# A change to a kernel

A Trainium2 kernel in Tile for eight cores. Each change is traced through the code before it is run; then its result is given, and at the end why.

## The inputs

From the reference program:

~~~python
kernel_name = 'mk_prb_d1_jaxref_r2_9d93a5'
~~~

The reference program's inputs, by name, type and shape, before any split over the cores:

~~~text
L0_attn_x: bfloat16 [2, 4096, 512]
L0_attn_A_ssm: bfloat16 [512, 16]
L0_attn_B_ssm: bfloat16 [512, 16]
L0_attn_C_ssm: bfloat16 [512, 16]
L0_attn_D_ssm: bfloat16 [512]
L0_attn_scale1: bfloat16 [512]
L0_attn_scale2: bfloat16 [512]
L0_attn_w1: bfloat16 [512, 2048]
L0_attn_b1: bfloat16 [2048]
L0_attn_w2: bfloat16 [2048, 512]
L0_attn_b2: bfloat16 [512]
L0_ffn_w_gate: bfloat16 [1408, 512]
L0_ffn_w_up: bfloat16 [1408, 512]
L0_ffn_w_down: bfloat16 [512, 1408]
~~~

## The kernel

This version passes the check below. Lines that stand in the diff are not repeated here, as marked.

~~~python
# ... lines 1 to 3 stand in the diff
from concourse.libnrt import (
    PhysicalAddress,
    get_dma_mask_from_physical,
    logical_to_physical_core_id,
)
BF = mybir.dt.bfloat16
F32 = mybir.dt.float32
U16 = mybir.dt.uint16
ALU = mybir.AluOpType
AF = mybir.ActivationFunctionType
AX = mybir.AxisListType.X
ET = mybir.EngineType
ALL = [list(range(8))]
def input_shard_spec():
    all8 = ("core_a", "core_b", "hbm")
    return {
        "L0_attn_x": ("core_a", ("core_b", "hbm"), None),
        "L0_attn_A_ssm": (all8, None),
        "L0_attn_B_ssm": (all8, None),
        "L0_attn_C_ssm": (all8, None),
        "L0_attn_D_ssm": (all8,),
        "L0_attn_scale1": (all8,),
        "L0_ffn_w_gate": ("core_a", ("core_b", "hbm")),
        "L0_ffn_w_up": ("core_a", ("core_b", "hbm")),
        "L0_ffn_w_down": (all8, None),
    }
def _consts():
    eye = np.eye(128, dtype=np.float32)
    mats = np.zeros((128, 128 + 128 + 8 + 512), np.float32)
    mats[:, 0:128] = eye
    mats[:, 128:256] = eye[::-1]
    for p in range(128):
# ... lines 36 to 50 stand in the diff
    ins = {k: full(v) for k, v in ins.items()}
    outs = [full(o) for o in outs]
    V, S, G, PE = nc.vector, nc.scalar, nc.gpsimd, nc.tensor
    x_d = ins["L0_attn_x"][0]
    out = outs[0].rearrange("b s d -> (b s) d")
    mats_np, f_np = _consts()
    mats_d = nc.inline_tensor(mats_np)
    f_d = nc.inline_tensor(f_np)
    kr_d = nc.dram_tensor("kr_d", [256, 64], BF)
    land = nc.dram_tensor("land_d", [8, 8, 128, 512], BF)
    from contextlib import ExitStack
# ... lines 62 to 355 stand in the diff
                phys = lambda k: logical_to_physical_core_id(arm.logical - rank + k, node, trn_type="TRN2")
                if rank:
                    root = phys(0)
                    pa = PhysicalAddress.from_phys(root)
                    cc.remote_dma(land[c, rank], o[:], remote_sem=cc.sems[c], pid=pa.pnc, routing_id=pa.rid, dma_engine_mask=get_dma_mask_from_physical(arm.pa.phys, root))
                else:
                    if c == 0:
                        cc.wait_entry_barrier(synchronizes=[land[:]])
                    tot = sum(bin(get_dma_mask_from_physical(phys(k), arm.pa.phys)).count("1") for k in range(1, 8))
                    cc.wait_inc(cc.sems[c], tot, acquire=[land[c]])
# ... lines 366 to 388 stand in the diff
~~~

## The check

Each version is built for the chip and then run in the instruction-level simulator with its race detector on. The run must end, and the outputs must be finite and agree with the reference within bounds. A version can fail by a data race, a semaphore race, a deadlock, NaN or inf, wrong values, a read of memory that it has not written, or a refusal by the build. The simulator fills memory that was never written with NaN and refuses most reads of bytes that still belong to an earlier tile. Tile gives a tile its slot at its first write; tiles of one tag take their slots in the order in which the code first writes them, while other ready work may be reordered; a deadlock over slots is found when the kernel is built.

## Change 1, to the kernel above

~~~diff
--- before.py
+++ after.py
@@ -1,3 +1,4 @@
+import ml_dtypes
 import numpy as np
 import concourse.bass as bass
 from concourse import mybir
@@ -36,15 +37,20 @@
         mats[p, 256 + p // 16] = 1.0
         for m in range(8):
             mats[p, 264 + m * 64:264 + (m + 1) * 64] = 1.0 if m == p // 16 else 0.0
-    f = np.zeros((128, 8 + 128 + 129 + 128), np.float32)
+    f = np.zeros((128, 20 + 128 + 129 + 128), np.float32)
     f[:, 0] = -np.arange(128)
-    f[:, 1] = 1e-5
-    f[:, 2] = 1e-6
+    f[:, 2:4] = -1.0 / 512
+    f[:, 4:6] = 1.0 / 512
+    f[:, 6:8] = 1e-5
+    f[:, 8:10] = 1e-6
+    f[:, 10:14] = -0.5
+    f[:, 14] = -1.0
+    f[:, 15] = 1.0
     dt = np.exp(np.linspace(np.log(0.001), np.log(0.1), 16)).astype(np.float32)
-    f[:, 8:136] = np.tile(dt, 8)[None]
-    f[:, 136:265] = -np.arange(129, dtype=np.float32)[None]
-    f[:, 265:393] = eye
-    return mats, f
+    f[:, 20:148] = np.tile(dt, 8)[None]
+    f[:, 148:277] = -np.arange(129, dtype=np.float32)[None]
+    f[:, 277:405] = eye
+    return mats.astype(ml_dtypes.bfloat16), f
 def kernel(tc, ins, outs):
     nc = tc.nc
     full = lambda t: t[tuple(slice(None) for _ in t.shape)]
@@ -62,294 +68,331 @@
     with ExitStack() as es:
         P = es.enter_context(tc.sbuf_pool(name="main", bufs=1))
         ps = es.enter_context(tc.psum_pool(name="ps", bufs=1))
+        es.enter_context(tc.manual_schedule(engines={ET.PE, ET.DVE, ET.Activation, ET.Pool, ET.SP}))
         def psum(tag, shape, dt=F32):
             bufs = {"gu": 4, "tp": 2, "mm": 2}[tag]
             return ps.tile(shape, dt, tag=tag, name=tag, bufs=bufs)
-        def T(shape, dt=BF, name=None, pool=None, **kw):
-            return (pool or P).tile(shape, dt, name=name, **kw)
-        wraw = T([88, 2, 8, 128], name="wraw")
-        nc.sync.dma_start(out=wraw[:, 0], in_=ins["L0_ffn_w_gate"].rearrange("(p n) h -> p n h", n=8))
-        nc.scalar.dma_start(out=wraw[:, 1], in_=ins["L0_ffn_w_up"].rearrange("(p n) h -> p n h", n=8))
+        def T(shape, dt=BF, name=None, tag=None, bufs=1):
+            return P.tile(shape, dt, name=name, tag=tag or name, bufs=bufs)
+        TT, TS = V.tensor_tensor, V.tensor_scalar
+        GT = G.tensor_tensor
+        act = S.activation
+        wraw = T([88, 2, 2, 4, 128], name="wraw", tag="w1")
+        for a, k in enumerate(("w_gate", "w_up")):
+            (nc.sync, nc.scalar)[a].dma_start(out=wraw[:, :, a], in_=ins[f"L0_ffn_{k}"].rearrange("(u p n) h -> p u n h", u=2, n=4))
         xs = T([128, 8, 512], name="xs")
         xv = x_d.rearrange("(c p) d -> p c d", p=128)
-        nc.sync.dma_start(out=xs[:, 0:4], in_=xv[:, 0:4])
-        nc.scalar.dma_start(out=xs[:, 4:8], in_=xv[:, 4:8])
+        cm = T([128, mats_np.shape[1]], name="cm")
         cf = T([128, f_np.shape[1]], F32, name="cf")
-        nc.sync.dma_start(out=cf[:], in_=f_d[:, :])
-        cm = T([128, mats_np.shape[1]], name="cm")
-        nc.gpsimd.dma_start(out=cm[:], in_=mats_d[:, :])
+        nc.sync.dma_start(out=xs[:, 0:2], in_=xv[:, 0:2])
+        nc.scalar.dma_start(out=cf[:], in_=f_d[:, :])
+        nc.scalar.dma_start(out=cm[:], in_=mats_d[:, :])
+        nc.sync.dma_start(out=xs[:, 2:4], in_=xv[:, 2:4])
+        nc.sync.dma_start(out=xs[:, 4:8], in_=xv[:, 4:8])
         ident, flip, mask8 = cm[:, 0:128], cm[:, 128:256], cm[:, 256:264]
         maskx = cm[:, 264:776]
-        negj, epsln, epsrms = cf[:, 0:1], cf[:, 1:2], cf[:, 2:3]
-        dtr = cf[:, 8:136]
-        iota, idf = cf[:, 136:265], cf[:, 265:393]
+        negj = cf[:, 0:1]
+        cneg, c512, ceps, ceps6, chalf = (cf[:, 2 * i:2 * i + 2] for i in range(1, 6))
+        cm1, c1 = cf[:, 14:15], cf[:, 15:16]
+        dtr = cf[:, 20:148]
+        iota, idf = cf[:, 148:277], cf[:, 277:405]
         abc = T([8, 3, 128], name="abc")
         for i, k in enumerate("ABC"):
-            nc.sync.dma_start(out=abc[:, i], in_=ins[f"L0_attn_{k}_ssm"].rearrange("(g m) n -> g (m n)", m=8))
+            G.dma_start(out=abc[:, i], in_=ins[f"L0_attn_{k}_ssm"].rearrange("(g m) n -> g (m n)", m=8))
         s1g = T([8, 8], name="s1g")
-        nc.sync.dma_start(out=s1g[:], in_=ins["L0_attn_scale1"].rearrange("(g m) -> g m", m=8))
+        G.dma_start(out=s1g[:], in_=ins["L0_attn_scale1"].rearrange("(g m) -> g m", m=8))
         ds = T([1, 2, 64], name="ds")
-        nc.sync.dma_start(out=ds[:, 0], in_=ins["L0_attn_D_ssm"].unsqueeze(0))
-        nc.sync.dma_start(out=ds[:, 1], in_=ins["L0_attn_scale1"].unsqueeze(0))
-        vec20 = T([20, 128], name="vec20")
-        nc.sync.dma_start(out=vec20[0:16, :], in_=ins["L0_attn_b1"].rearrange("(f p) -> f p", p=128))
-        nc.sync.dma_start(out=vec20[16:20, :], in_=ins["L0_attn_scale2"].rearrange("(f p) -> f p", p=128))
-        b2b = T([128, 512], name="b2b")
-        nc.sync.dma_start(out=b2b[:], in_=ins["L0_attn_b2"].unsqueeze(0).broadcast_to([128, 512]))
-        wdraw = T([64, 1408], name="wdraw")
-        nc.sync.dma_start(out=wdraw[:], in_=ins["L0_ffn_w_down"])
-        nhalf = T([128, 8], F32, name="nhalf")
-        G.memset(nhalf[:], -0.5)
-        def scales(amax, np_, n, tag, pool, bufs=1):
-            s = pool.tile([128, n], BF, name=f"s_{tag}", bufs=bufs)
-            r32 = pool.tile([128, n], F32, name=f"r32_{tag}", bufs=bufs)
-            r = pool.tile([128, n], BF, name=f"r_{tag}", bufs=bufs)
-            V.tensor_scalar(s[0:np_], amax, 1.0 / 6.0, 1e-12, op0=ALU.mult, op1=ALU.max)
-            V.reciprocal(r32[0:np_], s[0:np_])
-            V.tensor_copy(r[0:np_], r32[0:np_])
+        G.dma_start(out=ds[:, 0], in_=ins["L0_attn_D_ssm"].unsqueeze(0))
+        G.dma_start(out=ds[:, 1], in_=ins["L0_attn_scale1"].unsqueeze(0))
+        abrd = T([128, 1024], name="abrd", tag="sc0", bufs=2)
+        G.dma_start(out=abrd[:], in_=ins["L0_attn_A_ssm"].rearrange("d n -> (d n)").unsqueeze(0).broadcast_to([128, 1024]))
+        wgu_t = T([128, 2, 8, 704], name="wgu", tag="wgu")
+        wgu = [wgu_t[:, u] for u in range(2)]
+        xnp = T([128, 8, 4, 16, 8], name="xnp")
+        xqT = T([128, 4, 1024], name="xqT")
+        us = T([128, 8, 8, 64], name="us", tag="us")
+        ur = T([128, 8, 512], name="ur", tag="ur")
+        vp = T([128, 8, 8, 128], name="vp", tag="big1")
+        G.memset(vp[:].rearrange("p a b c -> p (a b c)").bitcast(mybir.dt.uint32), 0)
+        D0 = T([128, 8, 2, 32], F32, name="D0", tag="hT7")
+        kr = T([128, 2, 64], name="kr")
+        si = T([128, 8, 2, 32], name="si")
+        G.memset(kr[:, 1], 0.0)
+        G.memset(D0[:], 0.0)
+        G.memset(si[:], 0.0)
+        def scales(amax, np_, n, tag, bufs=1):
+            s = T([128, n], name=f"s_{tag}", bufs=bufs)
+            r = T([128, n], name=f"r_{tag}", bufs=bufs)
+            TS(s[0:np_], amax, 1.0 / 6.0, 1e-12, op0=ALU.mult, op1=ALU.max)
+            with nc.allow_low_precision("block scale reciprocal"):
+                V.reciprocal(r[0:np_], s[0:np_])
             return s, r
-        def round4(xr, m, np_):
-            V.tensor_scalar(m.bitcast(U16), xr.bitcast(U16), 0x7FFF, None, op0=ALU.bitwise_and)
-            V.tensor_scalar(m, m, 64.0, 96.0, op0=ALU.mult, op1=ALU.max)
-            V.tensor_tensor(xr, xr, m, op=ALU.add)
-            V.tensor_tensor(xr, xr, m, op=ALU.subtract)
-        wgu = [T([128, 8, 704], name=f"wgu{u}") for u in range(2)]
-        wd = T([128, 8, 704], name="wd")
-        yr = T([128, 8, 512], name="yr")
-        xn = T([128, 8, 512], name="xn")
-        xqT = T([128, 4, 1024], name="xqT")
-        with tc.sbuf_pool(name="early", bufs=1) as E:
-            wam = T([88, 2, 64], F32, name="wam", pool=E)
-            V.tensor_reduce(wam[:].rearrange("p a b -> p (a b)"), wraw[:].rearrange("p a n (b j) -> p (a n b) j", j=16), axis=AX, op=ALU.max, apply_absolute_value=True)
-            ws, wr = scales(wam[:].rearrange("p a b -> p (a b)"), 88, 128, "w", E)
-            wx = T([88, 2048], name="wx", pool=E)
-            wm = T([88, 2048], name="wm", pool=E)
-            wq = T([88, 2, 8, 128], name="wq", pool=E)
-            V.tensor_tensor(wx[:].rearrange("p (b j) -> p b j", j=16), wraw[:].rearrange("p a n (b j) -> p (a n b) j", j=16), wr[0:88].unsqueeze(2).broadcast_to([88, 128, 16]), op=ALU.mult)
-            round4(wx[:], wm[:], 88)
-            V.tensor_tensor(wq[:].rearrange("p a n (j b) -> p (a n) b j", b=8), wx[:].rearrange("p (a b j) -> p a b j", b=8, j=16), ws[0:88].rearrange("p (a b) -> p a b", b=8).unsqueeze(3).broadcast_to([88, 16, 8, 16]), op=ALU.mult)
-            wT = T([128, 2, 2, 16, 22], name="wT", pool=E)
+        def round4(xr, m):
+            TS(m.bitcast(U16), xr.bitcast(U16), 0x7FFF, None, op0=ALU.bitwise_and)
+            TS(m, m, 64.0, 96.0, op0=ALU.mult, op1=ALU.max)
+            TT(xr, xr, m, op=ALU.add)
+            TT(xr, xr, m, op=ALU.subtract)
+        def gather(dst, src):
+            with tc.collective(replica_groups=ALL, shared_outs=[dst], sems=1) as cc:
+                inc = cc.remote_dma_broadcast_einops(dst, src, remote_sem=cc.sems[0], repeat="R p f -> S p R f")
+                cc.wait_inc(cc.sems[0], inc, acquire=[dst])
+        def exchange(dst, src):
+            with tc.collective(replica_groups=ALL, shared_outs=[dst], sems=1) as cc:
+                inc = cc.remote_dma_broadcast_einops(dst, src, remote_sem=cc.sems[0], rearrange="R p S f -> S p R f")
+                cc.wait_inc(cc.sems[0], inc, acquire=[dst])
+        def w_quant(u):
+            raw = wraw[:, u].rearrange("p a n (b j) -> p (a n b) j", j=16)
+            wam = T([88, 64], F32, name="wam", bufs=2)
+            V.tensor_reduce(wam[:], raw, axis=AX, op=ALU.max, apply_absolute_value=True)
+            s, r = scales(wam[:], 88, 64, "w", 2)
+            wx = T([88, 1024], name="wx", tag="sc0", bufs=2)
+            wm = T([88, 1024], name="wm", tag="sc1", bufs=2)
+            wq = T([88, 1024], name="wq", tag="sc2", bufs=2)
+            TT(wx[:].rearrange("p (b j) -> p b j", j=16), raw, r[0:88].unsqueeze(2).broadcast_to([88, 64, 16]), op=ALU.mult)
+            round4(wx[:], wm[:])
+            TT(wq[:].rearrange("p (c j b) -> p c b j", b=8, j=16), wx[:].rearrange("p (c b j) -> p c b j", b=8, j=16), s[0:88].rearrange("p (c b) -> p c b", b=8).unsqueeze(3).broadcast_to([88, 8, 8, 16]), op=ALU.mult)
+            return wq
+        def w_send(u, wq):
+            wT = T([128, 2, 16, 22], name="wT", tag=("hT3", "hT2")[u])
+            tp = psum("tp", [128, 2, 4, 88], BF)
             for a in range(2):
-                tp = psum("tp", [128, 8, 88], BF)
-                for n in range(8):
-                    PE.transpose(tp[:, n], wq[:, a, n, :], ident[0:88, 0:88])
-                for u in range(2):
-                    S.copy(wT[:, u, a].rearrange("p (jj n) b -> p jj n b", jj=2), tp[:, :, u * 44:(u + 1) * 44].rearrange("p n (b jj) -> p jj n b", jj=2))
-            for u in range(2):
-                with tc.collective(replica_groups=ALL, shared_outs=[wgu[u][:]], sems=1) as cc:
-                    inc = cc.remote_dma_broadcast_einops(wgu[u][:], wT[:, u].rearrange("p a j b -> p (a j b)"), remote_sem=cc.sems[0], repeat="R p f -> S p R f")
-                    cc.wait_inc(cc.sems[0], inc, acquire=[wgu[u][:]])
-            mv = T([128, 8, 2], F32, name="mv", pool=E)
-            st = T([128, 8, 6], F32, name="st", pool=E)
-            rstd = T([128, 8], F32, name="rstd", pool=E)
-            ru = T([128, 8], F32, name="ru", pool=E)
-            tmp8 = T([128, 8], F32, name="tmp8", pool=E)
-            us = T([128, 8, 8, 64], name="us", pool=E)
-            for h in range(2):
-                hs = slice(4 * h, 4 * h + 4)
-                for c in range(4 * h, 4 * h + 4):
-                    V.bn_stats(st[:, c], xs[:, c])
-                    V.bn_aggr(mv[:, c], st[:, c])
-                var = mv[:, hs, 1]
-                V.tensor_scalar(rstd[:, hs], var, 1e-5, None, op0=ALU.add)
-                G.tensor_tensor(rstd[:, hs], rstd[:, hs], nhalf[:, 0:4], op=ALU.pow)
-                V.tensor_tensor(tmp8[:, hs], rstd[:, hs], rstd[:, hs], op=ALU.mult)
-                V.tensor_tensor(tmp8[:, hs], tmp8[:, hs], var, op=ALU.mult)
-                V.tensor_scalar(tmp8[:, hs], tmp8[:, hs], 1e-6, None, op0=ALU.add)
-                G.tensor_tensor(ru[:, hs], tmp8[:, hs], nhalf[:, 0:4], op=ALU.pow)
-                V.tensor_tensor(ru[:, hs], ru[:, hs], rstd[:, hs], op=ALU.mult)
-                for c in range(4 * h, 4 * h + 4):
-                    un = E.tile([128, 512], BF, name="un", bufs=2)
-                    V.tensor_scalar(un[:], xs[:, c], mv[:, c, 0:1], ru[:, c:c + 1], op0=ALU.subtract, op1=ALU.mult)
-                    fp = psum("mm", [128, 512])
-                    PE.matmul(fp[:], flip, un[:], start=True, stop=True)
-                    S.copy(us[:, :, c, :], fp[:].rearrange("p (s m) -> p s m", s=8))
-                    V.tensor_scalar(xn[:, c], xs[:, c], mv[:, c, 0:1], rstd[:, c:c + 1], op0=ALU.subtract, op1=ALU.mult)
-            ur = T([128, 8, 512], name="ur", pool=E)
-            with tc.collective(replica_groups=ALL, shared_outs=[ur[:]], sems=1) as cc:
-                inc = cc.remote_dma_broadcast_einops(ur[:], us[:].rearrange("p s c m -> p s (c m)"), remote_sem=cc.sems[0], rearrange="R p S f -> S p R f")
-                cc.wait_inc(cc.sems[0], inc, acquire=[ur[:]])
-            ea = T([8, 128], F32, name="ea", pool=E)
-            ac = T([8, 2, 128], F32, name="ac", pool=E)
-            om = T([8, 128], F32, name="om", pool=E)
-            rea = T([8, 128], F32, name="rea", pool=E)
-            S.activation(ea[:], abc[:, 0], AF.Exp)
-            V.tensor_tensor(ac[:, 0], ea[:], dtr[0:8], op=ALU.mult)
-            S.activation(om[:], ac[:, 0], AF.Exp, scale=-1.0)
-            V.tensor_scalar(om[:], om[:], -1.0, 1.0, op0=ALU.mult, op1=ALU.add)
-            V.reciprocal(rea[:], ea[:])
-            V.tensor_tensor(om[:], om[:], rea[:], op=ALU.mult)
-            V.tensor_tensor(om[:], om[:], abc[:, 1], op=ALU.mult)
-            V.tensor_tensor(om[:], om[:], abc[:, 2], op=ALU.mult)
-            V.tensor_tensor(ac[:, 1].rearrange("g (m n) -> g m n", n=16), om[:].rearrange("g (m n) -> g m n", n=16), s1g[:].unsqueeze(2).broadcast_to([8, 8, 16]), op=ALU.mult)
-            arow_p = psum("tp", [128, 2, 8])
+                for n in range(4):
+                    PE.transpose(tp[:, a, n], wq[:, (a * 4 + n) * 128:(a * 4 + n + 1) * 128], ident[0:88, 0:88])
+            for a in range(2):
+                S.copy(wT[:, a].rearrange("p (pp n) b -> p n pp b", n=4), tp[:, a].rearrange("p n (b pp) -> p n pp b", pp=4))
+            gather(wgu[u], wT[:].rearrange("p a j b -> p (a j b)"))
+        sx = T([128, 8], F32, name="sx")
+        nm = T([128, 8], F32, name="nm")
+        vs = T([128, 8], F32, name="vs")
+        rstd = T([128, 8], F32, name="rstd")
+        kk = T([128, 8], F32, name="kk")
+        nb = T([128, 8], F32, name="nb")
+        def ln_sum(g):
+            for c in (2 * g, 2 * g + 1):
+                junk = T([128, 512], name="junk", bufs=1)
+                act(junk[:], xs[:, c], AF.Identity, accum_out=sx[:, c:c + 1])
+            q = slice(2 * g, 2 * g + 2)
+            GT(nm[:, q], sx[:, q], cneg, op=ALU.mult)
+        def ln_sq(g):
+            for c in (2 * g, 2 * g + 1):
+                junk = T([128, 512], name="junk", bufs=1)
+                act(junk[:], xs[:, c], AF.Square, bias=nm[:, c:c + 1], accum_out=vs[:, c:c + 1])
+            q = slice(2 * g, 2 * g + 2)
+            GT(vs[:, q], vs[:, q], c512, op=ALU.mult)
+            GT(rstd[:, q], vs[:, q], ceps, op=ALU.add)
+            GT(rstd[:, q], rstd[:, q], chalf, op=ALU.pow)
+            GT(nb[:, q], nm[:, q], rstd[:, q], op=ALU.mult)
+        fks = {}
+        def ln_k(g):
+            q = slice(2 * g, 2 * g + 2)
+            GT(kk[:, q], rstd[:, q], rstd[:, q], op=ALU.mult)
+            GT(kk[:, q], kk[:, q], vs[:, q], op=ALU.mult)
+            GT(kk[:, q], kk[:, q], ceps6, op=ALU.add)
+            GT(kk[:, q], kk[:, q], chalf, op=ALU.pow)
+            for c in (2 * g, 2 * g + 1):
+                fks[c] = T([128, 128], name="fk", bufs=4)
+                GT(fks[c][:], flip, kk[:, c:c + 1].broadcast_to([128, 128]), op=ALU.mult)
+        def ln_xn(g):
+            for c in (2 * g, 2 * g + 1):
+                act(xnp[:, c].rearrange("p k j b -> p k b j"), xs[:, c].rearrange("p (k b j) -> p k b j", b=8, j=16), AF.Identity, bias=nb[:, c:c + 1], scale=rstd[:, c:c + 1])
+        xn_nat = lambda c: xnp[:, c].rearrange("p k j b -> p k b j")
+        def flips(g):
+            for c in (2 * g, 2 * g + 1):
+                fp = psum("mm", [128, 512])
+                PE.matmul(fp[:], fks[c][:], xnp[:, c].rearrange("p k j b -> p (k j b)"), start=True, stop=True)
+                S.copy(us[:, :, c, :].rearrange("p (k s) (b j) -> p k s b j", s=2, j=16), fp[:].rearrange("p (k j s b) -> p k s b j", k=4, j=16, s=2))
+        def x_quant(g):
+            cs = slice(2 * g, 2 * g + 2)
+            xam = T([128, 64], F32, name="xam", bufs=2)
+            V.tensor_reduce(xam[:].rearrange("p (k b) -> p k b", b=8), xnp[:, cs].rearrange("p c k j b -> p (c k) b j"), axis=AX, op=ALU.max, apply_absolute_value=True)
+            s, r = scales(xam[:], 128, 64, "x", 2)
+            xr = T([128, 1024], name="xr", tag="sc0", bufs=2)
+            xm = T([128, 1024], name="xm", tag="sc1", bufs=2)
+            xrv = xr[:].rearrange("p (k j b) -> p k j b", j=16, b=8)
+            bc = lambda t: t[:].rearrange("p (k b) -> p k b", b=8).unsqueeze(2).broadcast_to([128, 8, 16, 8])
+            TT(xrv, xnp[:, cs].rearrange("p c k j b -> p (c k) j b"), bc(r), op=ALU.mult)
+            round4(xr[:], xm[:])
+            TT(xrv, xrv, bc(s), op=ALU.mult)
+            return xr
+        def x_tr(g, xr):
+            tp = psum("tp", [128, 2, 4, 128], BF)
+            for i in range(8):
+                PE.transpose(tp[:, i // 4, i % 4], xr[:, i * 128:(i + 1) * 128], ident)
+            S.copy(xqT[:, :, g * 256:(g + 1) * 256].rearrange("p k (c t) -> p c k t", c=2), tp[:])
+        ea = T([8, 128], F32, name="ea", tag="x1", bufs=4)
+        ac = T([8, 2, 128], F32, name="ac")
+        om = T([8, 128], F32, name="om")
+        rea = T([8, 128], F32, name="rea", tag="x1", bufs=4)
+        arow = T([128, 2, 8], F32, name="arow")
+        dA128 = T([128, 8], F32, name="dA128")
+        mc = T([128, 8, 8], name="mc")
+        dsum = T([1, 64], name="dsum")
+        ek = T([128, 8, 130], name="ek", tag="hT5")
+        abx = T([128, 1024], F32, name="abx", tag="yr")
+        toep = T([128, 128, 64], name="toep", tag="big0")
+        def par_a():
+            act(ea[:], abc[:, 0], AF.Exp)
+            GT(ac[:, 0], ea[:], dtr[0:8], op=ALU.mult)
+            act(om[:], ac[:, 0], AF.Exp, scale=-1.0)
+            act(abx[:], abrd[:], AF.Exp)
+            GT(rea[:], ea[:], cm1[0:8].broadcast_to([8, 128]), op=ALU.pow)
+            GT(om[:], c1[0:8].broadcast_to([8, 128]), om[:], op=ALU.subtract)
+            GT(om[:], om[:], rea[:], op=ALU.mult)
+            GT(om[:], om[:], abc[:, 1], op=ALU.mult)
+            GT(om[:], om[:], abc[:, 2], op=ALU.mult)
+            GT(ac[:, 1].rearrange("g (m n) -> g m n", n=16), om[:].rearrange("g (m n) -> g m n", n=16), s1g[:].unsqueeze(2).broadcast_to([8, 8, 16]), op=ALU.mult)
+            GT(dsum[:], ds[:, 0], ds[:, 1], op=ALU.mult)
+        def par_b():
+            arow_p = psum("mm", [128, 2, 8])
             for i in range(2):
                 PE.transpose(arow_p[:, i], ac[:, i], idf[0:8, 0:8])
-            arow = T([128, 2, 8], F32, name="arow", pool=E)
-            V.tensor_copy(arow[:], arow_p[:])
-            dA128 = T([128, 8], F32, name="dA128", pool=E)
-            S.activation(dA128[:], arow[:, 0], AF.Exp, scale=-128.0)
-            D0 = T([128, 8, 2, 32], F32, name="D0", pool=E)
-            G.memset(D0[:], 0.0)
-            G.tensor_copy(D0[:, :, :, 1:32], dA128[:].unsqueeze(2).unsqueeze(3).broadcast_to([128, 8, 2, 31]))
-            mc = T([128, 8, 8], name="mc", pool=E)
-            V.tensor_tensor(mc[:], mask8.unsqueeze(1).broadcast_to([128, 8, 8]), arow[:, 1].unsqueeze(2).broadcast_to([128, 8, 8]), op=ALU.mult)
-            dsum = T([1, 64], name="dsum", pool=E)
-            V.tensor_tensor(dsum[:], ds[:, 0], ds[:, 1], op=ALU.mult)
-            ek = T([128, 8, 130], name="ek", pool=E)
+            S.copy(arow[:], arow_p[:])
+            act(dA128[:], arow[:, 0], AF.Exp, scale=-128.0)
+            GT(mc[:], mask8.unsqueeze(1).broadcast_to([128, 8, 8]), arow[:, 1].unsqueeze(2).broadcast_to([128, 8, 8]), op=ALU.mult)
             for g in range(8):
-                S.activation(ek[:, g, 0:129], iota, AF.Exp, scale=arow[:, 0, g:g + 1])
-            kp = psum("tp", [128, 64])
+                act(ek[:, g, 0:129], iota, AF.Exp, scale=arow[:, 0, g:g + 1])
+            kp = psum("mm", [128, 64])
             for g in range(8):
                 PE.matmul(kp[:, 8 * g:8 * g + 8], ek[:, g, 0:128], mc[:, g], start=(g == 0), stop=False)
                 PE.matmul(kp[:, 8 * g:8 * g + 8], ident[0:1, :], dsum[:, 8 * g:8 * g + 8], start=False, stop=(g == 7))
-            kr = T([128, 2, 64], name="kr", pool=E)
-            G.memset(kr[:, 1], 0.0)
-            V.tensor_copy(kr[:, 0], kp[:])
+            S.copy(kr[:, 0], kp[:])
             nc.sync.dma_start(out=kr_d[0:127, :], in_=kr[0:127, 1])
             nc.sync.dma_start(out=kr_d[127:255, :], in_=kr[:, 0])
-            toep = T([128, 128, 64], name="toep", pool=E)
             nc.sync.dma_start(out=toep[:].rearrange("p i m -> p (i m)"), in_=bass.AP(kr_d[:, :].tensor, 0, [[64, 128], [1, 8192]]))
-            abrd = T([128, 1024], name="abrd", pool=E)
-            a_flat = ins["L0_attn_A_ssm"].rearrange("d n -> (d n)")
-            nc.scalar.dma_start(out=abrd[:], in_=a_flat.unsqueeze(0).broadcast_to([128, 1024]))
-            abx = T([128, 1024], F32, name="abx", pool=E)
-            S.activation(abx[:], abrd[:], AF.Exp)
-            V.tensor_tensor(abx[:].rearrange("p (g q) -> p g q", q=128), abx[:].rearrange("p (g q) -> p g q", q=128), dtr.unsqueeze(1).broadcast_to([128, 8, 128]), op=ALU.mult)
-            vp = T([128, 8, 8, 128], name="vp", pool=E)
-            G.memset(vp[:].rearrange("p a b c -> p (a b c)").bitcast(mybir.dt.uint32), 0)
+        def par_c():
+            av = abx[:].rearrange("p (g q) -> p g q", q=128)
+            GT(av, av, dtr.unsqueeze(1).broadcast_to([128, 8, 128]), op=ALU.mult)
             vpa = vp[:]
             vdiag = bass.AP(vpa.tensor, vpa.offset, [list(vpa.ap[0]), [1024, 8], [144, 8], [1, 16]])
-            S.activation(vdiag, abx[:].rearrange("p (g m n) -> p g m n", m=8, n=16), AF.Exp, scale=negj)
-            ucols = ur[:].rearrange("p r (c m) -> p m (r c)", m=64)
+            act(vdiag, abx[:].rearrange("p (g m n) -> p g m n", m=8, n=16), AF.Exp, scale=negj)
+            G.tensor_copy(D0[:, :, :, 1:32], dA128[:].unsqueeze(2).unsqueeze(3).broadcast_to([128, 8, 2, 31]))
+        ucols = ur[:].rearrange("p r (c m) -> p m (r c)", m=64)
+        so = T([128, 512], F32, name="so", tag="hT6")
+        sm = T([128, 8, 8, 64], name="sm", tag="wd")
+        def states():
             zp = psum("mm", [128, 8, 64])
             for g in range(8):
                 for m in range(8):
                     PE.matmul(zp[:, g], vp[:, g, m], ucols[:, 8 * g + m], start=(g == 0 and m == 0), stop=(g == 7 and m == 7))
-            so = T([128, 512], F32, name="so", pool=E)
             V.tensor_tensor_scan(so[:], D0[:].rearrange("p a b c -> p (a b c)"), zp[:].rearrange("p a b -> p (a b)"), 0.0, op0=ALU.mult, op1=ALU.add)
-            si = T([128, 8, 2, 32], name="si", pool=E)
-            G.memset(si[:], 0.0)
             sov = so[:].rearrange("p (g b c) -> p g b c", g=8, b=2)
             for b in range(2):
-                V.tensor_tensor(si[:, :, b, 1:32], sov[:, :, b, 0:31], arow[:, 1].unsqueeze(2).broadcast_to([128, 8, 31]), op=ALU.mult)
-            sm = T([128, 8, 8, 64], name="sm", pool=E)
-            ys = T([128, 8, 8, 64], name="ys", pool=E)
+                TT(si[:, :, b, 1:32], sov[:, :, b, 0:31], arow[:, 1].unsqueeze(2).broadcast_to([128, 8, 31]), op=ALU.mult)
+            for g in range(8):
+                TT(sm[:, g], si[:, g].rearrange("p b c -> p (b c)").unsqueeze(1).broadcast_to([128, 8, 64]), maskx.rearrange("p (m c) -> p m c", m=8), op=ALU.mult)
+        def apply(ys, gs):
             ysv = ys[:].rearrange("p s c m -> p m (s c)")
-            for g in range(8):
-                V.tensor_tensor(sm[:, g], si[:, g].rearrange("p b c -> p (b c)").unsqueeze(1).broadcast_to([128, 8, 64]), maskx.rearrange("p (m c) -> p m c", m=8), op=ALU.mult)
-                yp = psum("gu", [128, 8, 64])
+            for g in gs:
+                yp = psum("mm", [128, 8, 64])
                 for m in range(8):
                     PE.matmul(yp[:, m], toep[:, :, 8 * g + m], ucols[:, 8 * g + m], start=(m == 0), stop=False)
                 PE.matmul(yp[:].rearrange("p m c -> p (m c)"), ek[:, g, 1:129], sm[:, g].rearrange("p m c -> p (m c)"), start=False, stop=True)
                 S.copy(ysv[:, 8 * g:8 * g + 8], yp[:])
-            with tc.collective(replica_groups=ALL, shared_outs=[yr[:]], sems=1) as cc:
-                inc = cc.remote_dma_broadcast_einops(yr[:], ys[:].rearrange("p s c m -> p s (c m)"), remote_sem=cc.sems[0], rearrange="R p S f -> S p R f")
-                cc.wait_inc(cc.sems[0], inc, acquire=[yr[:]])
-            xam = T([128, 8, 32], F32, name="xam", pool=E)
-            for c2 in range(4):
-                cs = slice(2 * c2, 2 * c2 + 2)
-                V.tensor_reduce(xam[:, cs].rearrange("p c b -> p (c b)"), xn[:, cs].rearrange("p c (b j) -> p (c b) j", j=16), axis=AX, op=ALU.max, apply_absolute_value=True)
-                s, r = scales(xam[:, cs].rearrange("p c b -> p (c b)"), 128, 64, "x", E, bufs=2)
-                xr = E.tile([128, 1024], BF, name="xr", bufs=2)
-                xm = E.tile([128, 1024], BF, name="xm", bufs=2)
-                xrv = xr[:].rearrange("p (k j b) -> p k j b", j=16, b=8)
-                V.tensor_tensor(xrv, xn[:, cs].rearrange("p c (k b j) -> p (c k) j b", b=8, j=16), r[:].rearrange("p (k b) -> p k b", b=8).unsqueeze(2).broadcast_to([128, 8, 16, 8]), op=ALU.mult)
-                round4(xr[:], xm[:], 128)
-                V.tensor_tensor(xrv, xrv, s[:].rearrange("p (k b) -> p k b", b=8).unsqueeze(2).broadcast_to([128, 8, 16, 8]), op=ALU.mult)
-                tp = psum("tp", [128, 2, 4, 128], BF)
-                for i in range(8):
-                    PE.transpose(tp[:, i // 4, i % 4], xr[:, i * 128:(i + 1) * 128], ident)
-                S.copy(xqT[:, :, c2 * 256:(c2 + 1) * 256].rearrange("p k (c t) -> p c k t", c=2), tp[:])
-            dam = T([64, 88], F32, name="dam", pool=E)
-            V.tensor_reduce(dam[:], wdraw[:].rearrange("p (b j) -> p b j", j=16), axis=AX, op=ALU.max, apply_absolute_value=True)
-            s, r = scales(dam[:], 64, 88, "d", E)
-            dx = T([64, 1408], name="dx", pool=E)
-            dm = T([64, 1408], name="dm", pool=E)
-            dq = T([64, 1408], name="dq", pool=E)
-            V.tensor_tensor(dx[:].rearrange("p (b j) -> p b j", j=16), wdraw[:].rearrange("p (b j) -> p b j", j=16), r[0:64].unsqueeze(2).broadcast_to([64, 88, 16]), op=ALU.mult)
-            round4(dx[:], dm[:], 64)
-            V.tensor_tensor(dq[:].rearrange("p (h j b) -> p h b j", h=4, j=16), dx[:].rearrange("p (h b j) -> p h b j", h=4, j=16), s[0:64].rearrange("p (h b) -> p h b", h=4).unsqueeze(3).broadcast_to([64, 4, 22, 16]), op=ALU.mult)
-            wdT = T([128, 11, 64], name="wdT", pool=E)
+        def wd_quant():
+            dq = []
+            for h in range(2):
+                raw = wdraw[:, h * 704:(h + 1) * 704].rearrange("p (b j) -> p b j", j=16)
+                dam = T([64, 44], F32, name="dam", bufs=2)
+                V.tensor_reduce(dam[:], raw, axis=AX, op=ALU.max, apply_absolute_value=True)
+                s, r = scales(dam[:], 64, 44, "d", 2)
+                dx = T([64, 704], name="dx", tag="sc0", bufs=2)
+                dm = T([64, 704], name="dm", tag="sc1", bufs=2)
+                dh = T([64, 704], name="dq", tag="sc2", bufs=2)
+                TT(dx[:].rearrange("p (b j) -> p b j", j=16), raw, r[0:64].unsqueeze(2).broadcast_to([64, 44, 16]), op=ALU.mult)
+                round4(dx[:], dm[:])
+                TT(dh[:].rearrange("p (h j b) -> p h b j", h=2, j=16), dx[:].rearrange("p (h b j) -> p h b j", h=2, j=16), s[0:64].rearrange("p (h b) -> p h b", h=2).unsqueeze(3).broadcast_to([64, 2, 22, 16]), op=ALU.mult)
+                dq.append(dh)
+            return dq
+        def wd_send(dq):
+            wdT = T([128, 11, 64], name="wdT")
             tp = psum("tp", [128, 11, 64], BF)
             for i in range(11):
-                PE.transpose(tp[:, i], dq[:, i * 128:(i + 1) * 128], ident[0:64, 0:64])
+                if i == 5:
+                    PE.transpose(tp[0:64, 5], dq[0][:, 640:704], ident[0:64, 0:64])
+                    PE.transpose(tp[64:128, 5], dq[1][:, 0:64], ident[0:64, 0:64])
+                elif i < 5:
+                    PE.transpose(tp[:, i], dq[0][:, i * 128:(i + 1) * 128], ident[0:64, 0:64])
+                else:
+                    PE.transpose(tp[:, i], dq[1][:, i * 128 - 704:i * 128 - 576], ident[0:64, 0:64])
             S.copy(wdT[:], tp[:])
-            with tc.collective(replica_groups=ALL, shared_outs=[wd[:]], sems=1) as cc:
-                inc = cc.remote_dma_broadcast_einops(wd[:], wdT[:].rearrange("p a b -> p (a b)"), remote_sem=cc.sems[0], repeat="R p f -> S p R f")
-                cc.wait_inc(cc.sems[0], inc, acquire=[wd[:]])
-        L = es.enter_context(tc.sbuf_pool(name="late", bufs=1, reuse_waits="tile"))
-        w1 = T([128, 4, 2048], name="w1", pool=L)
-        nc.sync.dma_start(out=w1[:], in_=ins["L0_attn_w1"].rearrange("(k p) f -> p k f", p=128))
-        w2 = T([128, 16, 512], name="w2", pool=L)
-        nc.sync.dma_start(out=w2[:], in_=ins["L0_attn_w2"].rearrange("(f p) d -> p f d", p=128))
-        vp20 = psum("tp", [128, 20], BF)
-        PE.transpose(vp20[:], vec20[:], ident[0:20, 0:20])
-        bs = T([128, 20], F32, name="bs", pool=L)
-        V.tensor_copy(bs[:], vp20[:])
-        h2T = T([128, 4, 1024], name="h2T", pool=L)
-        res = T([128, 8, 512], name="res", pool=L)
-        ss = T([128, 8], F32, name="ss", pool=L)
-        r2 = T([128, 8], F32, name="r2", pool=L)
-        hT = T([128, 8, 11, 128], name="hT", pool=L)
-        gT = T([128, 2, 16, 512], name="gT", pool=L)
+            gather(wd[:], wdT[:].rearrange("p a b -> p (a b)"))
+        hs, hTs = {}, {}
         def gate_up(c):
-            h = L.tile([128, 1408], BF, name="h", bufs=3)
+            h = hs[c] = T([128, 1408], name="h", bufs=6)
             for q in range(4):
-                half, u = q // 2, q % 2
+                half, u = q % 2, q // 2
                 gp = psum("gu", [128, 352])
                 up = psum("gu", [128, 352])
                 for a, pt in enumerate((gp, up)):
                     for k in range(4):
                         PE.matmul(pt[:], xqT[:, k, c * 128:(c + 1) * 128], wgu[u][:, half * 4 + k, a * 352:(a + 1) * 352], start=(k == 0), stop=(k == 3))
-                sg = L.tile([128, 352], BF, name="sg", bufs=4)
-                S.activation(sg[:], gp[:], AF.Silu)
-                V.tensor_tensor(h[:, q * 352:(q + 1) * 352], sg[:], up[:], op=ALU.mult)
-            return h
-        def quant_h(c, h):
-            hm = L.tile([128, 1408], BF, name="hm", bufs=2)
-            am = L.tile([128, 88], F32, name="am", bufs=2)
+                sg = T([128, 352], name="sg", bufs=4)
+                act(sg[:], gp[:], AF.Silu)
+                ub = T([128, 352], name="ub", bufs=4)
+                S.copy(ub[:], up[:])
+                qq = half * 2 + u
+                TT(h[:, qq * 352:(qq + 1) * 352], sg[:], ub[:], op=ALU.mult)
+        def h_quant(c):
+            h = hs[c]
+            hm = T([128, 1408], name="hm", tag="sc1", bufs=2)
+            am = T([128, 88], F32, name="am", bufs=2)
             V.tensor_reduce(am[:], h[:].rearrange("p (q j b) -> p q b j", q=4, j=16), axis=AX, op=ALU.max, apply_absolute_value=True)
-            s, r = scales(am[:], 128, 88, "h", L, bufs=2)
+            s, r = scales(am[:], 128, 88, "h", bufs=2)
             hv = h[:].rearrange("p (q j b) -> p q j b", q=4, j=16)
             bc = lambda t: t[:].rearrange("p (q b) -> p q b", q=4).unsqueeze(2).broadcast_to([128, 4, 16, 22])
-            V.tensor_tensor(hv, hv, bc(r), op=ALU.mult)
-            round4(h[:], hm[:], 128)
-            G.tensor_tensor(hv, hv, bc(s), op=ALU.mult)
+            TT(hv, hv, bc(r), op=ALU.mult)
+            round4(h[:], hm[:])
+            GT(hv, hv, bc(s), op=ALU.mult)
+        def h_tr(c):
+            h = hs[c]
+            hT = hTs[c] = T([128, 11, 128], name=f"hT{c}")
             for lo, n in ((0, 6), (6, 5)):
                 tp = psum("tp", [128, n, 128], BF)
                 for i in range(n):
                     PE.transpose(tp[:, i], h[:, (lo + i) * 128:(lo + i + 1) * 128], ident)
-                S.copy(hT[:, c, lo:lo + n], tp[:])
-        def a_norm(c):
-            x1 = L.tile([128, 512], BF, name="x1", bufs=2)
-            V.tensor_tensor(x1[:].rearrange("p (r m) -> p r m", m=64), xn[:, c].rearrange("p (r m) -> p r m", m=64), yr[:].rearrange("p r (c m) -> p c r m", m=64)[:, c], op=ALU.add)
-            sq = L.tile([128, 512], BF, name="sq", bufs=2)
-            S.activation(sq[:], x1[:], AF.Square, accum_out=ss[:, c:c + 1])
-            V.tensor_scalar(r2[:, c:c + 1], ss[:, c:c + 1], 1.0 / 512, 1e-6, op0=ALU.mult, op1=ALU.add)
-            G.tensor_tensor(r2[:, c:c + 1], r2[:, c:c + 1], nhalf[:, 0:1], op=ALU.pow)
-            G.tensor_tensor(res[:, c], xs[:, c], b2b[:], op=ALU.add)
-            G.tensor_tensor(res[:, c], res[:, c], x1[:], op=ALU.add)
-            h2 = L.tile([128, 512], BF, name="h2", bufs=2)
-            V.tensor_scalar(h2[:], x1[:], r2[:, c:c + 1], None, op0=ALU.mult)
-            tp = psum("tp", [128, 4, 128], BF)
+                S.copy(hT[:, lo:lo + n], tp[:])
+        ss = T([128, 8], F32, name="ss")
+        r2 = T([128, 8], F32, name="r2")
+        def a_norm(hf):
+            x1s, h2s = [], []
+            cs = range(4 * hf, 4 * hf + 4)
+            for c in cs:
+                x1 = T([128, 512], name="x1", bufs=4)
+                x1s.append(x1)
+                TT(x1[:].rearrange("p (k r b j) -> p k r b j", k=4, r=2, j=16), xnp[:, c].rearrange("p k j (r b) -> p k r b j", r=2), yr[:].rearrange("p (k r) (c b j) -> p c k r b j", r=2, c=8, j=16)[:, c], op=ALU.add)
+                junk = T([128, 512], name="junk", bufs=1)
+                act(junk[:], x1[:], AF.Square, accum_out=ss[:, c:c + 1])
+            sl = slice(4 * hf, 4 * hf + 4)
+            GT(r2[:, sl], ss[:, sl], cf[:, 4:5].broadcast_to([128, 4]), op=ALU.mult)
+            GT(r2[:, sl], r2[:, sl], cf[:, 8:9].broadcast_to([128, 4]), op=ALU.add)
+            GT(r2[:, sl], r2[:, sl], cf[:, 10:14], op=ALU.pow)
+            for c, x1 in zip(cs, x1s):
+                h2 = T([128, 512], name="h2", tag=("sc0", "sc2")[c % 2], bufs=2)
+                h2s.append(h2)
+                TS(h2[:], x1[:], r2[:, c:c + 1], None, op0=ALU.mult)
             for k in range(4):
-                PE.transpose(tp[:, k], h2[:, k * 128:(k + 1) * 128], ident)
-            V.tensor_copy(h2T[:, :, c * 128:(c + 1) * 128], tp[:])
-        def mm1(hf):
-            for f in range(16):
+                tp = psum("tp", [128, 4, 128], BF)
+                for i in range(4):
+                    PE.transpose(tp[:, i], h2s[i][:, k * 128:(k + 1) * 128], ident)
+                act(h2T[:, k, hf * 512:(hf + 1) * 512], tp[:].rearrange("p i t -> p (i t)"), AF.Copy, scale=bs[:, 16 + k:17 + k])
+            for c, x1 in zip(cs, x1s):
+                GT(res[:, c], xs[:, c], b2b[:], op=ALU.add)
+                GT(res[:, c], res[:, c], x1[:], op=ALU.add)
+        gTs = {}
+        def mm1(hf, fs):
+            for f in fs:
                 pt = psum("mm", [128, 512])
                 for k in range(4):
                     PE.matmul(pt[:], w1[:, k, f * 128:(f + 1) * 128], h2T[:, k, hf * 512:(hf + 1) * 512], start=(k == 0), stop=(k == 3))
-                S.activation(gT[:, hf, f], pt[:], AF.Gelu, bias=bs[:, f:f + 1])
+                act(gTs[hf][:, f], pt[:], AF.Gelu, bias=bs[:, f:f + 1])
         def outp(c, cc):
             pt = psum("mm", [128, 512])
             for f in range(16):
-                PE.matmul(pt[:], gT[:, c // 4, f, (c % 4) * 128:(c % 4 + 1) * 128], w2[:, f], start=(f == 0), stop=False)
+                PE.matmul(pt[:], gTs[c // 4][:, f, (c % 4) * 128:(c % 4 + 1) * 128], w2[:, f], start=(f == 0), stop=False)
             for i in range(11):
-                PE.matmul(pt[:], hT[:, c, i], wd[:].rearrange("p r (i m) -> p i r m", m=64)[:, i], start=False, stop=(i == 10))
-            o = L.tile([128, 512], BF, name="o", bufs=3)
-            V.tensor_tensor(o[:], pt[:], res[:, c], op=ALU.add)
+                PE.matmul(pt[:], hTs[c][:, i], wd[:].rearrange("p r (i m) -> p i r m", m=64)[:, i], start=False, stop=(i == 10))
+            o = T([128, 512], name="o", tag="x1", bufs=4)
+            TT(o[:], pt[:], res[:, c], op=ALU.add)
             for arm in tc.SwitchCoreId([ET.Pool, ET.SP], n=128):
                 rank = arm.logical % 8
                 node = arm.node_id_4 & 1
@@ -366,23 +409,102 @@
                     nc.sync.dma_start(out=out[c * 128:(c + 1) * 128, :], in_=o[:])
                     ov = out.rearrange("(r c q p) d -> c q r (p d)", r=8, c=8, q=16)[c]
                     nc.sync.dma_start(out=ov[:, 1:8], in_=land[c, 1:8].rearrange("r (q p) d -> q r (p d)", q=16))
-        for k in range(4):
-            V.tensor_scalar(w1[:, k], w1[:, k], bs[:, 16 + k:17 + k], None, op0=ALU.mult)
-        hs = {}
-        for c in range(4):
-            hs[c] = gate_up(c)
-            quant_h(c, hs[c])
-        for c in range(4):
-            a_norm(c)
-        mm1(0)
-        for c in range(4, 8):
-            hs[c] = gate_up(c)
-            quant_h(c, hs[c])
-        for c in range(4, 8):
-            a_norm(c)
+        ln_sum(0)
+        ln_sum(1)
+        ln_sq(0)
+        wq0 = w_quant(0)
+        ln_sq(1)
+        w_send(0, wq0)
+        ln_xn(0)
+        par_a()
+        wq1 = w_quant(1)
+        ln_k(0)
+        ln_sum(2)
+        ln_sum(3)
+        w_send(1, wq1)
+        flips(0)
+        ln_k(1)
+        ln_xn(1)
+        par_b()
+        par_c()
+        xr = x_quant(0)
+        x_tr(0, xr)
+        ln_sq(2)
+        ln_sq(3)
+        flips(1)
+        vec20 = T([20, 128], name="vec20")
+        nc.sync.dma_start(out=vec20[0:16, :], in_=ins["L0_attn_b1"].rearrange("(f p) -> f p", p=128))
+        nc.sync.dma_start(out=vec20[16:20, :], in_=ins["L0_attn_scale2"].rearrange("(f p) -> f p", p=128))
+        b2b = T([128, 512], name="b2b")
+        nc.sync.dma_start(out=b2b[:], in_=ins["L0_attn_b2"].unsqueeze(0).broadcast_to([128, 512]))
+        wdraw = T([64, 1408], name="wdraw", tag="hT4")
+        nc.sync.dma_start(out=wdraw[:], in_=ins["L0_ffn_w_down"])
+        w1 = T([128, 4, 2048], name="w1")
+        nc.sync.dma_start(out=w1[:], in_=ins["L0_attn_w1"].rearrange("(k p) f -> p k f", p=128))
+        bs = T([128, 20], F32, name="bs")
+        gate_up(0)
+        ln_k(2)
+        ln_xn(2)
+        flips(2)
+        xr = x_quant(1)
+        x_tr(1, xr)
+        gate_up(1)
+        ln_k(3)
+        ln_xn(3)
+        flips(3)
+        exchange(ur[:], us[:].rearrange("p s c m -> p s (c m)"))
+        xr = x_quant(2)
+        gate_up(2)
+        x_tr(2, xr)
+        xr = x_quant(3)
+        gate_up(3)
+        x_tr(3, xr)
+        states()
+        gate_up(4)
+        ys = T([128, 8, 8, 64], name="ys", tag="us")
+        apply(ys, range(8))
+        yr = T([128, 8, 512], name="yr")
+        exchange(yr[:], ys[:].rearrange("p s c m -> p s (c m)"))
+        vp20 = psum("tp", [128, 20], BF)
+        PE.transpose(vp20[:], vec20[:], ident[0:20, 0:20])
+        S.copy(bs[:], vp20[:])
+        h_quant(0)
+        gate_up(5)
+        h_tr(0)
+        dq = wd_quant()
+        h_quant(1)
+        gate_up(6)
+        h_tr(1)
+        wd = T([128, 8, 704], name="wd")
+        wd_send(dq)
+        gate_up(7)
+        h2T = T([128, 4, 1024], name="h2T", tag="ur")
+        res = xs
+        w2 = T([128, 16, 512], name="w2", tag="wgu")
+        nc.sync.dma_start(out=w2[:], in_=ins["L0_attn_w2"].rearrange("(f p) d -> p f d", p=128))
+        gTs[0] = T([128, 16, 512], name="gT0", tag="big0")
+        gTs[1] = T([128, 16, 512], name="gT1", tag="big1")
+        a_norm(0)
+        mm1(0, range(8))
+        h_quant(2)
+        a_norm(1)
+        mm1(0, range(8, 16))
+        h_tr(2)
+        h_quant(3)
+        mm1(1, range(0, 4))
+        h_tr(3)
+        h_quant(4)
+        mm1(1, range(4, 8))
+        h_tr(4)
+        h_quant(5)
+        mm1(1, range(8, 16))
+        h_tr(5)
+        h_quant(6)
+        h_quant(7)
         with tc.collective(replica_groups=ALL, shared_outs=[land[:]], sems=8) as cc:
-            for c in range(4):
+            outp(0, cc)
+            h_tr(6)
+            outp(1, cc)
+            h_tr(7)
+            for c in range(2, 8):
                 outp(c, cc)
-            mm1(1)
-            for c in range(4, 8):
-                outp(c, cc)
~~~

### Trace

1. The diff, hunk by hunk.
 - Header: `ml_dtypes`; `mats` becomes bf16. `f` grows to 405 columns and gains constants at 2:16.
 - Setup: `manual_schedule` over five engines. One pool `main`; tags `w1`, `big0`, `big1`, `us`, `ur`, `yr`, `wd`, `wgu`, `hT0`–`hT7`, `sc0`–`sc2` and `x1` are shared.
 - LayerNorm moves from `bn_stats` to ACT sums. `xnp` is stored as (k j b). The flip matrix is scaled by `kk`.
 - Weights are quantized per half `u`; `wd` in two halves with a split transpose at i == 5.
 - `h` has 6 buffers, `x1` has 4; `res = xs`; scale2 moves from `w1` to `h2T`.
 - The tail fixes the program order of all stages.

2. Constants. `cneg, c512, ceps, ceps6, chalf` are `cf[:, 2i:2i+2]` for i = 1..5, so columns 2, 4, 6, 8, 10. They hold -1/512, 1/512, 1e-5, 1e-6, -0.5. `dtr` 20:148, `iota` 148:277 and `idf` 277:405 match the fills. `cm` is bf16 to bf16, so its DMA from ACT casts nothing, which HWDGE requires.

3. LayerNorm. `sx` times -1/512 is -mean. Square with bias `nm` sums (x-mean)², and times 1/512 gives the variance. `rstd` and `nb = nm*rstd` feed `ln_xn`. `kk = (rstd²·var+1e-6)^-0.5`, formerly multiplied into `ru`. The matmul with `fk[p,i] = flip[p,i]*kk[p]` scales source row p, so the value is the same. All `pow` calls are on Pool with SBUF operands. Order: ln_sq(g) precedes ln_k(g) and ln_xn(g) for every g in the tail.

4. Permutation of `us`. A column of `fp` is k·128+j·8+s·4+b and the feature is k·128+(4s+b)·16+j. The target row is 2k+s with inner b·16+j. They agree. GpSimd reads no PSUM here.

5. Weight rows. Is the new half split the old one? The load is `"(u p n) h -> p u n h"` with n=4: row = 352u+4p+n. With p = 4b+pp it is 352u+16b+(4pp+n), and `wT` stores j = 4pp+n, then b. The old form was 352u+16b+8jj+n. Same j, same b. In `gate_up`, q=1 gives half 1, u 0, and `qq` = 2, where the old q=2 had half 1, u 0. The columns of `h` agree.

6. `wd_send`. Half 0 holds columns 0..703. i=4 ends at 640; i=5 takes 640:704 into partitions 0:64 and `dq[1][:, 0:64]` into 64:128; i=6 takes 64:192; i=10 takes 576:704. Everything is covered once. An output start at partition 64 is a legal column tile, and both pieces read partitions 0:64, so they use one row tile. Transposes overwrite, so clearing bits of that bank loses nothing.

7. SBUF bytes per partition, padded to 32: w1 16384, xs 8192, cm 1568, cf 1632, abc/s1g/ds 1056, sc0 4096, wgu 22528, xnp 8192, xqT 8192, us 8192, ur 8192, big1 16384, eight hT 22528, kr/si 1280. That is 128416. The scales add 2176, wam 512, sc1 5632, sc2 4096, statistics 192, junk 1024, fk 1024, xam 512, x1 4096: 147680. ac/om/arow/dA/mc/dsum 1888, yr 8192, big0 16384, wd 11264, h 16896, wdT 1408, sg/ub 5632, dam/am 1088, ss/r2 64, vec20/b2b/bs 1376: 211872. About 208 KiB is usable, so about 1,000 bytes remain. PSUM is 4+2+2 banks, with no tile above 2048 bytes.

8. Slot deadlock under fixed order, `sc0` (2 slots): abrd, wx0, wx1, xr0, xr1, xr2, xr3, dx, dx, then the h2 tiles of even c. wx1 on DVE needs wx0 released, whose last reader is earlier on DVE, or abrd released by `act(abx[:], abrd[:], AF.Exp)`. ACT gets there after w_send(0), whose copies need only wq0, earlier on DVE. xr3 needs xr1, transposed by x_tr(1) before. `sc2`: dq0 and dq1 stay live until wd_send, and the next user is h2 in a_norm(0), after it.

9. `h`, 6 slots: gate_up(6) needs h0 freed by h_tr(0), and PE has it before gate_up(6). h_tr(0) needs Pool's multiply from h_quant(0), whose DVE part precedes gate_up(5). gate_up(7) needs h_tr(1), also earlier on PE. Could ACT close a ring through `sg`? The fifth `sg` of gate_up(6) waits on DVE, which waits on h_tr(0) transposes, and those need only `tp` copies already earlier on ACT. No ring forms.

10. `x1`, 4 slots: ea, rea, then four x1; a_norm(1)'s first x1 waits for Pool's residual adds in a_norm(0), issued before any Pool work of a_norm(1). `fk`: ln_k(2) follows flips(0), ln_k(3) follows flips(1). `hT2`/`hT3` hold wT until sent, `hT4` wdraw, `hT5` ek, `hT6` so, `hT7` D0; each last reader is issued well before its `h_tr`.

11. Large reuse. `ys` takes the slot of `us` after its exchange; `h2T` takes `ur` after apply; `w2` takes `wgu` after gate_up(7); gT0 takes `toep`, gT1 takes `vp`. Remote writes into `yr` (formerly abx) and `wd` (formerly sm) could hit a peer's old data. Each goes through `tc.collective(... shared_outs=[dst] ...)` with `acquire=[dst]`, which names the slot; the same wrapper carries every gather. The peers' readiness lies inside the builder.

12. Reads before writes. gate_up(c) needs xqT columns from x_tr(c//2); x_tr(1) precedes gate_up(2), x_tr(2) precedes gate_up(4), x_tr(3) precedes gate_up(6). `bs` is copied before a_norm(0). `kr[:, 1]`, `D0` and `si` are memset at the top. `res = xs` is updated in place after the last LayerNorm read, and `outp` reads it later.

13. Operand rank. In `a_norm` the TT has free dims k, r, b, j: four. The Trainium skill's page on DVE scalar operands says the tensor_tensor layout has three 3-D patterns. Is it refused? `x1` is contiguous and collapses to one dim; xnp has steps 128, 4, 1, 8 and (r b) merges to eight of step 1, leaving three; `yr` merges to (k r) step 512 and (b j) step 1, two. Each operand fits three dims if the builder merges; the merging itself is not printed. The flip copy on ACT reduces likewise.

14. Low precision: the bf16 reciprocal sits inside `nc.allow_low_precision`. `o` reads one PSUM operand, and the scan reads one, as VectorE demands.

15. Weighing. No wrong index, slot ring or missing write was found. The riskiest new accesses are the four-dim add in `a_norm`, closed if merging applies because every operand reduces to three dims, and the SBUF total with about 1,000 bytes spare. The slot order for `h` is closed by `h_tr(0)` and `h_tr(1)` standing before gate_up(6) and gate_up(7). The forecast is a pass, with a build refusal the main alternative.

Verdict before the run: it passes the check (chance of passing: 73 in 100).

### Result

The version passed the check.

## Why change 1 passed

A near version deadlocked:

~~~text
concourse.bass_interp.DeadlockException: Deadlock detected!
Tile w2_1268 (needed by I-1269, InstDMACopy from kernel.py::484) is waiting for a slot of tag 'wgu' of pool 'main' (bufs=1); all of that tag's slots are held by wgu_126.
Tile h_1006 (needed by I-1021, InstTensorTensor from kernel.py::334) is waiting for a slot of tag 'h' (without tag= or offset=, a tile's tag is its name) of pool 'main' (bufs=5); all of that tag's slots are held by h_390, h_491, h_586, h_671, h_818.
[cut]
~~~

From that version to this one (the hunks that bear on the fault; 4 others are left out):

~~~diff
--- before.py
+++ after.py
@@ -319,5 +319,5 @@
         hs, hTs = {}, {}
         def gate_up(c):
-            h = hs[c] = T([128, 1408], name="h", bufs=5)
+            h = hs[c] = T([128, 1408], name="h", bufs=6)
             for q in range(4):
                 half, u = q % 2, q // 2
@@ -469,14 +469,14 @@
         PE.transpose(vp20[:], vec20[:], ident[0:20, 0:20])
         S.copy(bs[:], vp20[:])
+        h_quant(0)
+        gate_up(5)
+        h_tr(0)
         dq = wd_quant()
-        gate_up(5)
+        h_quant(1)
+        gate_up(6)
+        h_tr(1)
         wd = T([128, 8, 704], name="wd")
         wd_send(dq)
-        h_quant(0)
-        gate_up(6)
-        h_tr(0)
-        h_quant(1)
         gate_up(7)
-        h_tr(1)
         h2T = T([128, 4, 1024], name="h2T", tag="ur")
         res = xs
~~~

The easiest place to break is the ring of `h` tiles. `bufs=6` lets `gate_up(0)` to `gate_up(5)` take slots without waiting. `gate_up(6)` reuses the first slot, freed once `h_tr(0)` has read it, and `h_tr(0)` stands earlier and needs only `h_quant(0)`, issued before `gate_up(5)`. `gate_up(7)` likewise follows `h_quant(1)` and `h_tr(1)`.

The near version had `bufs=5` and issued `gate_up(5)` before `h_quant(0)`. Its message shows five `h` tiles holding every slot while a TensorTensor needs `h_1006`. `h_1006` is the sixth `h` tile, so the waiting instruction is its first write, the multiply `TT(h[:, qq * 352:(qq + 1) * 352], sg[:], ub[:], op=ALU.mult)` of `gate_up(5)`, and the earliest release of a slot is by `h_tr(0)`. That multiply sits on VectorE ahead of `h_quant(0)`, without which `h_tr(0)` cannot run, so VectorE waits on its own later work. The wait of `w2` on `wgu` is likely downstream, since the blocked `gate_up` calls still read the weights.

The rule comes from the message, from the order in the code under `manual_schedule`, and from the Trainium skill's page "PSUM — Partial Sum Buffer", which has VectorE's queue strictly FIFO: a slot must not be awaited ahead of the work that frees it on one queue. Whether either hunk alone would suffice was not run.

The trace in hindsight. Step 9 decided it, with step 15 repeating its ordering.

Step 9 is false in "The fifth `sg` of gate_up(6)": `for q in range(4)` makes four `sg` tiles per call, and `bufs=4` holds them all, so no fifth exists there. The conclusion that no ring forms stands. Step 1 is too wide in listing `hT0`–`hT7` as shared: only `hT2` to `hT7` have a second user, and `hT0` and `hT1` have none.

The SBUF total of step 7 recounts to 211872 bytes, with about 1,000 spare.

Step 11 rested on peer readiness inside the builder, and step 13 on merging that is not printed. The pass settles both for the build and simulator, along with the tight space; it settles nothing about the chip.

To carry over. When a hand-ordered schedule recycles a tag's slots, check for each tile past the buffer count that none of the work which frees its slot, neither the freeing reads nor what they need, stands behind the tile's first write on that write's queue.
